# A change to a kernel

A Trainium2 kernel in raw Bass. Each change is traced through the code before it is run; then its result is given, and at the end why.

## The inputs

From the reference program:

~~~python
kernel_name = 'mk_sandwich_d1_jaxref_r8_5be1b3'
~~~

The reference program's inputs, by name, type and shape:

~~~text
L0_attn_hidden_states: float32 [2, 2048, 256]
L0_attn_ln_w: float32 [256]
L0_attn_ln_b: float32 [256]
L0_attn_W_in: float32 [256, 1288]
L0_attn_dt_bias: float32 [8]
L0_attn_A_log: float32 [8]
L0_attn_D: float32 [8]
L0_attn_norm_w: float32 [512]
L0_attn_W_out: float32 [512, 256]
L0_attn_fc1_w: float32 [256, 1024]
L0_attn_fc1_b: float32 [1024]
L0_attn_fc2_w: float32 [1024, 256]
L0_attn_fc2_b: float32 [256]
L0_ffn_gate_w: float32 [8, 256]
L0_ffn_w1: float32 [8, 176, 256]
L0_ffn_w2: float32 [8, 176, 256]
L0_ffn_w3: float32 [8, 256, 176]
L0_ffn_sw1: float32 [352, 256]
L0_ffn_sw2: float32 [352, 256]
L0_ffn_sw3: float32 [256, 352]
~~~

## The kernel

This version passes the check below. Parts that the changes do not touch are left out, as marked.

~~~python
from contextlib import ExitStack
import numpy as np
# ... lines 3 to 8 stand in the diff
ALU = mybir.AluOpType
ACT = mybir.ActivationFunctionType
AX_X = mybir.AxisListType.X
P = 128
DM = 256
KD = DM // P
NH, HD, NG, JH = 8, 64, 2, 4
DI = NH * HD
XB = NG * HD
INTER = 1024
KF = INTER // P
CH = 4
TB = CH * P
NE, EI = 8, 176
NX = NE + 2
EK = EI // 2
EPS = 1e-5
XBD = 2 * XB + NH
# ... lines 27 to 32 stand in the diff
    def __init__(self, eng, sem, per):
        self.eng, self.sem, self.per, self.base, self.n = eng, sem, per, 0, 0
    def start(self, base):
        self.base, self.n = base, 0
    def link(self, ins, carry=None):
        self.n += 1
        ins.then_inc(self.sem, 1)
        self.eng.wait_ge(self.sem, self.base + self.n)
        if carry is not None:
            self.eng.sem_inc(carry, 1)
    def mark(self, ins):
        self.n += 1
        ins.then_inc(self.sem, 1)
    def wait(self, carry=None):
        self.eng.wait_ge(self.sem, self.base + self.n)
        if carry is not None:
            self.eng.sem_inc(carry, 1)
    def end(self):
# ... lines 51 to 57 stand in the diff
    W12N = w12.shape[1]
    HT = NT // 2
    SJ = slot_tiles(x.shape[0])
# ... lines 61 to 63 left out
    with ExitStack() as ctx:
        def sb(name, shape, dt=F32):
            return ctx.enter_context(nc.sbuf_tensor(name, shape, dt))
        def bank(name):
            return ctx.enter_context(nc.psum_tensor(name, [P, 512], F32))
# ... lines 69 to 81 stand in the diff
        ident_b = sb("ident_b", [P, P], BF16)
        ident4 = sb("ident4", [P, CH, P])
        nhalf = sb("nhalf", [P, CH])
# ... lines 85 to 89 left out
        st1 = sb("st1", [P, CH, 6])
        mvb = sb("mvb", [P, CH, 2])
        mv1 = sb("mv1", [P, NT + CH, 2])
        rs1 = sb("rs1", [P, NT + CH])
# ... lines 94 to 99 stand in the diff
        sz = sb("sz", [P, CH, DI])
        mid = sb("mid", [P, 2 * KF * TB])
# ... lines 102 to 108 left out
        L = mid[:, KF * TB:].rearrange("p (h t) -> p h t", h=NH)
        xdt = sb("xdt", [P, 2, DI])
# ... lines 111 to 116 stand in the diff
        t3 = sb("t3", [P, DI])
        yg = sb("yg", [P, DI])
# ... lines 119 to 121 left out
        ub = sb("ub", [P, DM])
        o = sb("o", [P, DM])
# ... lines 124 to 133 stand in the diff
        xsT = Mf[:, DM:3 * DM].rearrange("p (a k t) -> p a k t", a=2, k=KD)
        heT = Mf[0:EK, 3 * DM:5 * DM].rearrange("p (a k t) -> p a k t", a=2, k=2)
# ... lines 136 to 142 stand in the diff
        acc = behind[:, 8 * DM:12 * DM].rearrange("p (u b d) -> p u b d", u=2, b=2)
        fT = [hsT, cT]
        RT = [sz[:].rearrange("p c d -> p (c d)")[:, q * NT * NE:(q + 1) * NT * NE] for q in range(8)]
# ... lines 146 to 161 stand in the diff
        OB = [W[0], O]
        YO = [O, Y]
        s_x, s_cs, s_rw, s_sel, s_win = sem("s_x"), sem("s_cs"), sem("s_rw"), sem("s_sel"), sem("s_win")
# ... lines 165 to 173 stand in the diff
        z_done, pt_done, cum_done, fc1_done = sem("z_done"), sem("pt_done"), sem("cum_done"), sem("fc1_done")
        bc_done, g_done, inter_done, inc_done = sem("bc_done"), sem("g_done"), sem("inter_done"), sem("inc_done")
        y_done, yt_done, o_done = sem("y_done"), sem("yt_done"), sem("o_done")
        st_ready, rs_ready, v_ready, hst_ready = sem("st_ready"), sem("rs_ready"), sem("v_ready"), sem("hst_ready")
# ... lines 178 to 181 left out
        gelu_ready, scan_done, m_ready = sem("gelu_ready"), sem("scan_done"), sem("m_ready")
# ... lines 183 to 187 left out
        zf_ready, s_zero, vf_ready, lg_done, lg_ready = sem("zf_ready"), sem("s_zero"), sem("vf_ready"), sem("lg_done"), sem("lg_ready")
# ... lines 189 to 195 stand in the diff
        phase = []
        for ph in "bde":
            phase.append({n: sem(f"{n}_{ph}") for n in (
                "xt_done", "xt_ready", "h12_done", "silu_ready", "he_ready", "het_done", "het_ready",
                "y_done", "y_used") + {"b": ("xf_ready",), "d": (), "e": ("xf_ready", "step")}[ph]})
        s_load = [sem(f"s_load{k}") for k in range(4)]
# ... lines 202 to 207 left out
        GATE = 2 * EI
# ... lines 209 to 215 left out
        def _(sp):
            sp.dma_start(cs[:], cst).then_inc(s_cs, 16)
            sp.dma_start(xa[:, 0:CH, :], x_d[:, 0:CH, :]).then_inc(s_x, 16)
            sp.wait_ge(s_x, 16)
            with sp.Fori(1, NB) as i:
                sp.dma_start(xa[:, bass.ts(i, CH), :], x_d[:, bass.ts(i, CH), :]).then_inc(s_x, 16)
                sp.wait_ge(s_x, i * 16 + 16)
                sp.sem_inc(carry, 1)
            sp.dma_start(xa[:, NT:NT + CH, :], x_d[:, 0:CH, :]).then_inc(s_x, 16)
            sp.wait_ge(zf_ready, 1)
            zr = SLOTS // P
# ... lines 227 to 232 stand in the diff
                sp.dma_start(xl[:, q, :], xs_dram[q * P:(q + 1) * P, :]).then_inc(s_load[q], 16)
            with sp.Fori(0, SJ // 4) as j:
                for q in range(4):
                    sp.wait_ge(D["xt_done"], j * 4 + q + 1)
                    sp.dma_start(xl[:, q, :], xs_d[:, bass.ds(j * 4 + q + 4, 1), :].rearrange("p s d -> p (s d)")).then_inc(s_load[q], 16)
                for q in range(4):
                    sp.wait_ge(D["y_used"], j * 4 + q + 3)
                    sp.dma_start(eo_d[:, bass.ds(j * 4 + q, 1), :].rearrange("p s d -> p (s d)"), ob[:, q, :]).then_inc(s_store[q], 16)
# ... lines 241 to 248 left out
        def _(pe):
            def x_to_v(k, bk):
                for c in range(CH):
                    mm = pe.transpose(bk[:, c * P:(c + 1) * P], v[:, c, k * P:(k + 1) * P], ident)
                mm.then_inc(vt_done, 1)
# ... lines 254 to 261 left out
            def yT(i, c):
                pe.wait_ge(ygn_ready, i * 4 + c + 1)
                bk = X[0] if c < 3 else W[2]
                for k in range(DI // P):
                    mm = pe.transpose(bk[:, k * P:(k + 1) * P], ygn[:, k * P:(k + 1) * P], ident)
                mm.then_inc(yt_done, 1)
            def out_proj(i, c):
                pe.wait_ge(ynt_ready, i * 4 + c + 1)
                for k in range(DI // P):
                    mm = pe.matmul(OB[c % 2][:, 0:DM], ynT[:, k, :], wout_s[:, k, :], start=False, stop=(k == DI // P - 1))
                mm.then_inc(o_done, 1)
# ... lines 273 to 290 stand in the diff
            xbd_of(0, 1)
            ct_of(0, 0)
            with pe.Fori(0, NB) as i:
# ... lines 294 to 299 stand in the diff
                    ct_of(i, j)
# ... lines 301 to 304 left out
                for c in range(CH):
# ... lines 306 to 316 stand in the diff
                            mm = pe.transpose(ptb[0:3 * NH, q * P:(q + 1) * P], parts[:, q, :, :].rearrange("p a h -> p (a h)"), ident_b[:])
# ... lines 318 to 323 left out
                pe.wait_ge(s_fc1, 16)
                for f in range(KF):
                    if f < 3:
# ... lines 327 to 336 stand in the diff
                        pe.wait_ge(pwd_ready, i * 3 + 3)
                    if f >= 2:
                        pe.wait_ge(scan_done, i * 8 + f - 1)
                    pe.matmul(X[(f + 1) % 2][:, :], sel_b[:, f, :], partsT[:, :, :].rearrange("p c t -> p (c t)"),
# ... lines 341 to 348 stand in the diff
                        pe.wait_ge(s_reset, i + 1)
# ... lines 350 to 359 left out
                    for g in range(NG):
                        mm = pe.matmul(X[1][g * HD:(g + 1) * HD, 0:JH * HD],
# ... lines 362 to 368 stand in the diff
                        pe.wait_ge(t2_done, i * 4 + c)
                    for h, at in ((0, 0), (1, 1), (2, 2), (3, 3), (7, 6), (6, 5), (5, 4), (4, None)):
# ... lines 371 to 374 left out
                    if c == CH - 1:
# ... lines 376 to 388 stand in the diff
                        mm = pe.matmul(OB[c % 2][:, 0:DM], gT[:, k, c * P:(c + 1) * P], fc2_s[:, k, :],
                                       start=(k == 0), stop=False)
                pe.wait_ge(hst_ready, i * 2 + 4)
# ... lines 392 to 397 left out
            def turn_block(n):
                pe.wait_ge(vf_ready, n * 4 + 4)
                for k in range(KD):
                    for c in range(CH):
                        mm = pe.transpose(X[1 - k][:, c * P:(c + 1) * P], v[:, c, k * P:(k + 1) * P], ident)
                    mm.then_inc(ft_done, 1)
            def router(n, u):
                pe.wait_ge(ft_ready, n * 2 + 2)
# ... lines 406 to 415 stand in the diff
                    turn_block(i * 2 + u + 1)
                    router(i * 2 + u, u)
            pe.wait_ge(ft_ready, (NB - 2) * 2 + 2)
# ... lines 419 to 464 left out
            def ranks():
                pe.wait_ge(mm_ready, 1)
                pe.matmul(Y[:, 0:NT * NE], cs[:, C_INCL:C_INCL + P], RT[7], start=True, stop=True).then_inc(rk_done, 1)
                pe.matmul(W[2][:, 0:NT * NE], cs[:, C_ONES:C_ONES + P], RT[7], start=True, stop=True).then_inc(rk_done, 1)
            def banks_free(S_, tiles, firsts):
                pe.wait_ge(S_["he_ready"], firsts)
                pe.wait_ge(S_["het_ready"], firsts - 1)
# ... lines 472 to 477 stand in the diff
            def expert_of(n):
                return pe.value_load(eid[0:1, bass.ds(n, 1)], min_val=0, max_val=NE - 1)
# ... lines 480 to 482 left out
            pe.wait_ge(s_load[0], 16)
            for q in range(3):
                pe.wait_ge(s_load[q], 16)
# ... lines 486 to 490 left out
                if q == 2:
# ... lines 492 to 506 stand in the diff
                    for k in range(2):
# ... lines 508 to 515 left out
            pe.wait_ge(D["xt_ready"], SJ + 3)
# ... lines 517 to 523 stand in the diff
                    dve.bn_stats(st1[:, c, :], xa[:, n * CH + c, :]).then_inc(dve_st, 1)
                dve.wait_ge(dve_st, n * 4 + 4)
                dve.sem_inc(carry, 1)
                for c in range(CH):
# ... lines 528 to 533 stand in the diff
                for c in range(CH):
                    dve.tensor_scalar(v[:, c, :], xa[:, n * CH + c, :], mv1[:, n * CH + c, 0:1], nw[:, 5, c:c + 1],
# ... lines 536 to 542 stand in the diff
                dve.tensor_copy(ident4[:, c, :], ident).then_inc(dve_init, 1)
            dve.memset(S[:], 0.0).then_inc(dve_init, 1)
            dve.memset(partsT[:, :, 0:1], 0.0).then_inc(dve_init, 1)
            dve.wait_ge(aneg_ready, 1)
            dve.tensor_scalar(a_neg[:], a_neg[:], -1.0, None, ALU.mult).then_inc(dve_init, 1)
# ... lines 548 to 556 stand in the diff
                dve.tensor_copy(xbd[:, c, :], X[c % 2][:, 0:XBD]).then_inc(xb_ready, 1)
# ... lines 558 to 565 stand in the diff
                for c in range(2, CH):
# ... lines 567 to 596 left out
                dve.wait_ge(pt_done, i + 1)
# ... lines 598 to 608 stand in the diff
                def mask(c, g):
# ... lines 610 to 615 stand in the diff
                                      W[(2 * c + g) % 2 + 1][:, :].rearrange("p (h t) -> p h t", h=JH),
                                      L[:, g * JH:(g + 1) * JH, c * P:(c + 1) * P], ALU.mult).then_inc(m_ready, 1)
                def finish_a(c):
# ... lines 619 to 623 left out
                    dve.tensor_tensor(o[:], OB[c % 2][:, 0:DM], ub[:], ALU.add).then_inc(o_used, 1)
                    dve.wait_ge(o_used, i * 4 + c + 1)
                    ch.link(dve.bn_stats(st3[:], o[:]), carry)
                    dve.bn_aggr(mv3[:], st3[:]).then_inc(st3_ready, 1)
                def finish_b(c):
# ... lines 629 to 635 stand in the diff
# ... lines 636 to 646 left out
                    for g in range(NG):
                        q = slice(g * HD, (g + 1) * HD)
                        dve.tensor_tensor(S[q, :, g * HD:(g + 1) * HD], S[q, :, g * HD:(g + 1) * HD],
                                          X[1][q, 0:JH * HD].rearrange("p (j d) -> p j d", j=JH),
                                          ALU.add).then_inc(s_ready, 1)
# ... lines 652 to 655 left out
                    dve.tensor_tensor(t2[:], t1[:], Y[:, :], ALU.add).then_inc(t2_done, 1)
                    if c > 0:
                        finish_a(c - 1)
# ... lines 659 to 708 stand in the diff
            x_to_xf(B, HT, 1, 0)
            dve.wait_ge(lg_done, NB)
            dve.tensor_copy(RT[0], W[0][:, 0:NT * NE]).then_inc(lg_ready, 1)
# ... lines 712 to 755 left out
            link(dve.tensor_tensor(te(POSA), te(Y[:, 0:NT * NE]), OFF.rearrange("p (e t) -> p t e", e=NE), ALU.add))
# ... lines 757 to 763 stand in the diff
                                          iota[:, 0:SJ].unsqueeze(2).broadcast_to([P, SJ, NE]), ALU.is_le))
# ... lines 765 to 767 left out
                dve.tensor_copy(eid[:], eidf[:]).then_inc(eid_ready, 1)
            def gate(S_, a, n):
                dve.wait_ge(S_["silu_ready"], n)
                dve.tensor_tensor(he[:, a, :], hs_[:, a, :], W[a][:, EI:2 * EI], ALU.mult).then_inc(S_["he_ready"], 1)
# ... lines 772 to 810 left out
            def mix(m, u):
# ... lines 812 to 815 left out
                c5.mark(dve.scalar_tensor_tensor(a[0], gath[:, u, 0, 0, :], w[0][0], ysh[:, bass.ds(j, 1), :].rearrange("p s d -> p (s d)"),
                                                 ALU.mult, ALU.add))
# ... lines 818 to 823 stand in the diff
                dve.scalar_tensor_tensor(a[1], gath[:, u, 1, 1, :], w[1][1], a[1], ALU.mult, ALU.add).then_inc(gath_used, 1)
# ... lines 825 to 827 left out
                c5.wait(carry)
                for b in range(2):
                    dve.bn_aggr(mv5[:, u, b, :], st4[:, b, :]).then_inc(st5_ready, 1)
# ... lines 831 to 860 left out
            finish_out(HT // 2 - 1, 0)
# ... lines 862 to 874 stand in the diff
            def take_hs(n, k):
                act.wait_ge(vt_done, n * 2 + k + 1)
                act.activation(hsT[:, k, :], X[1 - k][:, :], ACT.Identity, bias=lnb[:, k:k + 1],
# ... lines 878 to 883 stand in the diff
# ... lines 884 to 888 left out
                act.activation(bT[:], X[0][:, :], ACT.Copy).then_inc(bt_ready, 1)
                for c in range(CH):
                    act.wait_ge(z_done, i * 4 + c + 1)
# ... lines 892 to 902 left out
                def take_y(c):
                    act.wait_ge(yt_done, i * 4 + c + 1)
                    bk = X[0] if c < 3 else W[2]
# ... lines 906 to 908 left out
                for c in range(CH):
# ... lines 910 to 916 left out
# ... lines 917 to 922 stand in the diff
                    if begun:
                        act.wait_ge(lg_done, n - 1)
                    for k in range(KD):
                        act.wait_ge(ft_done, n * 2 + k + 1)
                        act.activation(fT[u][:, k, :], X[1 - k][:, :], ACT.Copy).then_inc(ft_ready, 1)
# ... lines 928 to 942 left out
            def normed(j, s):
                t = j + HT
                act.activation(xf[:, 0, s, :], xa[:, bass.ds(t, 1), :].rearrange("p s d -> p (s d)"), ACT.Identity,
                               bias=nmf[:, bass.ds(t, 1)], scale=rsf[:, bass.ds(t, 1)]).then_inc(E["xf_ready"], 1)
# ... lines 947 to 978 left out
        def _(pool):
# ... lines 980 to 985 left out
            def norm_scales(n, link):
                pool.wait_ge(st_ready, n * 4 + 4)
                pool.sem_inc(carry, 1)
# ... lines 989 to 992 left out
                pool.tensor_copy(rs1[:, bass.ts(n, CH)], nw[:, 2, :]).then_inc(rs1_ready, 1)
# ... lines 994 to 1006 stand in the diff
                    return ap.rearrange("p (g j) -> p g j", g=NG).unsqueeze(3).broadcast_to([P, NG, JH, HD])
                def steps(c):
# ... lines 1009 to 1012 left out
                    pool.tensor_tensor(heads(xw[:, c % 2, :]), heads(xdt[:, c % 2, :]), bc(pwd[:, 1, c, :]),
# ... lines 1014 to 1022 stand in the diff
                    rsqrt(pc.link, r3[:, 1:2], r3[:, 0:1], mv3[:, 1:2]).then_inc(r3_ready, 1)
                for c in range(CH):
# ... lines 1025 to 1028 left out
                    pool.tensor_tensor(heads(dx[:]), xh, bc(rw[:, R_D:R_D + NH]), ALU.mult).then_inc(dx_ready, 1)
# ... lines 1030 to 1041 left out
                    pool.sem_inc(carry, 1)
                    pc.link(pool.tensor_scalar(rr[:, 1:2], rr[:, 0:1], 1.0 / DI, EPS, ALU.mult, ALU.add))
# ... lines 1044 to 1061 stand in the diff
                return bass.IndirectOffsetOnAxis(ap=posb[:, s, k, b:b + 1].bitcast(U32), axis=0)
            def scatter_four(r, begun):
                for q in range(4):
                    j = r * 4 + q
                    if begun:
                        pool.wait_ge(s_scat[0][q], r * 32)
                        pool.wait_ge(s_scat[1][q], r * 32)
                        pool.sem_inc(carry, 1)
                    places(j, q, j + 1)
                    for b in range(2):
                        pool.wait_ge(xg_ready if b else B["xf_ready"], j + 1)
# ... lines 1073 to 1079 stand in the diff
                scatter_four(r, True)
            for landed in s_scat[0] + s_scat[1]:
                pool.wait_ge(landed, 32 * HT // 4)
            for q in range(4):
                pool.wait_ge(s_store[q], 16 * (SJ // 4))
# ... lines 1085 to 1087 left out
            def last_scales(j, u):
# ... lines 1089 to 1092 left out
                pool.tensor_tensor(r5[:, u, 1, :], r5[:, u, 0, :], nhalf[:, 0:2], ALU.pow).then_inc(r5_ready, 1)
# ... lines 1094 to 1097 left out
            with pool.Fori(0, HT // 2 - 1) as m:
# ... lines 1099 to 1106 stand in the diff
                    gather(u, 1)
            last_scales(HT - 2, 0)
            last_scales(HT - 1, 1)
def kernel(**inputs):
# ... lines 1111 to 1116 left out
    w_in = g("W_in")
# ... lines 1118 to 1120 left out
    w_in = np.concatenate([w_in[:, :o1], w_in[:, o1 + cc:], c_cols], 1)
# ... lines 1122 to 1126 left out
    w12 = np.ascontiguousarray(np.concatenate(gates, 0).T)
    w3 = np.concatenate([f("sw3").T, f("w3").transpose(0, 2, 1).reshape(NE * EI, DM)], 0)
    cols = np.concatenate([g("ln_w").reshape(KD, P).T, g("ln_b").reshape(KD, P).T,
# ... lines 1130 to 1150 left out
~~~

## The check

Each version is built for the chip and then run in the instruction-level simulator with its race detector on. The run must end, and the outputs must be finite and agree with the reference within bounds. A version can fail by a data race, a semaphore race, a deadlock, NaN or inf, wrong values, a read of memory that it has not written, or a refusal by the build. The simulator fills memory that was never written with NaN and refuses most reads of bytes that still belong to an earlier tile. The race detector takes semaphore waits and drains, with what follows from them, as order. Queue order serves between TensorE's matmuls and transposes, except in the row-tile case below; on another engine it does not order a compute instruction's write after an earlier compute instruction's read, whatever the distance. It also counts as data races, when nothing orders them, two engines on one PSUM bank and 32-partition quadrant, reads included; two matmuls from different row tiles of one tiling mode into one bank and quadrant; and two Pool instructions in which different Q7 cores both read or both write the same 16 partitions, the cores being counted from each operand's start partition. A wait on an engine's compute instruction covers its earlier compute instructions. Most reads of SBUF or PSUM bytes last written under another tensor's name are refused, padding included.

## Change 1, to the kernel above

~~~diff
--- before.py
+++ after.py
@@ -3,6 +3,7 @@
 import concourse.bass as bass
 from concourse import mybir
 F32 = mybir.dt.float32
+F32R = mybir.dt.float32r
 BF16 = mybir.dt.bfloat16
 I32 = mybir.dt.int32
 U32 = mybir.dt.uint32
@@ -27,6 +28,8 @@
 A_MIN = -200.0
 C_ID, C_INCL, C_AFTER, C_ONES, C_IOTA, C_FIRST, C_COLS, C_KEEP = 0, 128, 256, 384, 512, 640, 648, 664
 NC_C = 672
+HIGH = -(1 << 12)
+WEIGHT_SPLITS = 3
 R_DTB, R_ALOG, R_D, R_FB = 0, 8, 16, 24
 NC_R = 24 + DM
 class Chain:
@@ -51,7 +54,7 @@
         assert self.n == self.per, self.n
 def slot_tiles(tokens):
     most = (2 * tokens + NE * (P - 1)) // P
-    return -(-most // 4) * 4
+    return -(-most // 8) * 8
 def build(nc, x, w_in, w_out, fc1, fc2, w12, w3, cst, rows, sel, out):
     NT = x.shape[0] // P
     NB = NT // CH
@@ -69,13 +72,33 @@
         def sem(name):
             return ctx.enter_context(nc.semaphore(name))
         xa = sb("xa", [P, NT + CH, DM])
-        win_s = sb("win_s", [P, KD, 2 * DI + XBD])
+        win_s = sb("win_s", [P, KD, XBD + P])
         late = sb("late", [P, 2 * NX * DM])
-        fc1_s = late[:, 0:KD * INTER].rearrange("p (k n) -> p k n", k=KD)
-        fc2_s = late[:, KD * INTER:KD * INTER + KF * DM].rearrange("p (k n) -> p k n", k=KF)
-        wout_s = late[:, KD * INTER + KF * DM:].rearrange("p (k n) -> p k n", k=DI // P)
+        fc2_s = late[:, 0:KF * DM].rearrange("p (k n) -> p k n", k=KF)
+        wout_s = late[:, KF * DM:KF * DM + DI // P * DM].rearrange("p (k n) -> p k n", k=DI // P)
         w3_s = late[0:EK, :].rearrange("p (k n) -> p k n", k=2 * NX)
+        SPLIT = [TB, DI, DI - P, INTER]
+        with nc.sbuf_tensor("split_s", [P, 2 * KD * sum(SPLIT)], F32R) as split_s:
+            at = [2 * KD * sum(SPLIT[:q]) for q in range(len(SPLIT) + 1)]
+            hr, z_r, c_r, fc1_r = (split_s[:, at[q]:at[q + 1]].rearrange("p (a k n) -> p a k n", a=2, k=KD)
+                                   for q in range(len(SPLIT)))
         w12_s = sb("w12_s", [P, KD, W12N])
+        xf = sb("xf", [P, 2, 4, DM])
+        rsm = sb("rsm", [P, 4, NT])
+        cw = sb("cw", [P, 2, NT])
+        posf = sb("posf", [P, 2, NT])
+        pos = sb("pos", [P, 2, NT + 2], I32)
+        tl = sb("tl", [P, 5, NE])
+        eidf = sb("eidf", [P, SJ + 4])
+        eid = sb("eid", [P, SJ + 4], I32)
+        posb = sb("posb", [P, 4, 2, 2], I32)
+        nmf = sb("nmf", [P, NT + CH])
+        st4 = sb("st4", [P, 2, 6])
+        mv5 = sb("mv5", [P, 2, 2, 2])
+        r5 = sb("r5", [P, 2, 2, 2])
+        taken = KD * W12N + 8 * DM + 10 * NT + 4 + 5 * NE + 2 * (SJ + 4) + 16 + NT + CH + 12 + 16
+        split_rest = sb("split_rest", [P, at[-1] - taken])
+        gate_s = sb("gate_s", [P, KD, NE])
         cs = sb("cs", [P, NC_C])
         rw = sb("rw", [P, NC_R])
         sel_b = sb("sel_b", [3 * NH, NH, P], BF16)
@@ -94,6 +117,7 @@
         nw = sb("nw", [P, 6, CH])
         v = sb("v", [P, CH, DM])
         hsT = sb("hsT", [P, KD, TB])
+        high = sb("high", [P, 1], I32)
         xbd = sb("xbd", [P, CH, XBD])
         cT = sb("cT", [P, JH, TB])
         bT = sb("bT", [P, TB])
@@ -111,6 +135,14 @@
         xw = sb("xw", [P, 2, DI])
         dx = sb("dx", [P, DI])
         M = sb("M", [P, 2, NH, P])
+        raw = mid[:, KF * TB:KF * TB + KD * sum(SPLIT[1:])]
+        made = mid[:, NH * P:NH * P + KD * (SPLIT[1] + SPLIT[2])]
+        two = lambda ap: ap.rearrange("p (k n) -> p k n", k=KD)
+        z_w, c_w, fc1_w = (two(raw[:, o:o + KD * n]) for o, n in (
+            (0, DI), (KD * DI, DI - P), (KD * (2 * DI - P), INTER)))
+        weight_splits = [(z_w, two(made[:, 0:KD * DI]), z_r), (c_w, two(made[:, KD * DI:]), c_r),
+                         (fc1_w, two(M[:].rearrange("p a h t -> p (a h t)")), fc1_r)]
+        hs_made = M[:, 0].rearrange("p h t -> p (h t)").rearrange("p (k n) -> p k n", k=KD)
         S = sb("S", [P, JH, P])
         t1 = sb("t1", [P, DI])
         t2 = sb("t2", [P, DI])
@@ -124,10 +156,12 @@
         st3 = sb("st3", [P, 6])
         mv3 = sb("mv3", [P, 2])
         r3 = sb("r3", [P, 2])
-        mvf = sb("mvf", [P, NT + CH, 2])
-        rsf = sb("rsf", [P, NT + CH])
-        nmf = sb("nmf", [P, NT + CH])
-        posb = sb("posb", [P, 4, 2, 2], I32)
+        stf = sb("stf", [P, CH, 6])
+        mvg = sb("mvg", [P, CH, 2])
+        nf = sb("nf", [P, 2, CH])
+        mvf_all = sb("mvf_all", [P, CH + NT + CH, 2])
+        rsf_all = sb("rsf_all", [P, CH + NT + CH])
+        mvf, rsf = mvf_all[:, CH:, :], rsf_all[:, CH:]
         zero = sb("zero", [P, 1, DM])
         Mf = M[:].rearrange("p a h t -> p (a h t)")
         xfT = Mf[:, 0:DM].rearrange("p (k t) -> p k t", k=KD)
@@ -136,7 +170,6 @@
         hs_ = Mf[:, 5 * DM:5 * DM + 2 * EI].rearrange("p (a n) -> p a n", a=2)
         he = Mf[:, 5 * DM + 2 * EI:5 * DM + 4 * EI].rearrange("p (a n) -> p a n", a=2)
         ysh = mid[:, 0:HT * DM].rearrange("p (t d) -> p t d", t=HT)
-        xf = win_s[:].rearrange("p k n -> p (k n)")[:, 0:8 * DM].rearrange("p (b s d) -> p b s d", b=2, s=4)
         behind = mid[:, KF * TB:]
         xl = behind[:, 0:4 * DM].rearrange("p (s d) -> p s d", s=4)
         ob = behind[:, 4 * DM:8 * DM].rearrange("p (s d) -> p s d", s=4)
@@ -146,16 +179,6 @@
         RC = [cT[:].rearrange("p c d -> p (c d)")[:, q * NT * NE:(q + 1) * NT * NE] for q in range(5)]
         gath = cT[:].rearrange("p c d -> p (c d)")[:, 0:8 * DM].rearrange("p (u b k d) -> p u b k d", u=2, b=2, k=2)
         grid = cT[:].rearrange("p c d -> p (c d)")[:, 5 * NT * NE:5 * NT * NE + SJ * NE]
-        rsm = sb("rsm", [P, 4, NT])
-        cw = sb("cw", [P, 2, NT])
-        posf = sb("posf", [P, 2, NT])
-        pos = sb("pos", [P, 2, NT], I32)
-        tl = sb("tl", [P, 5, NE])
-        eidf = sb("eidf", [P, SJ + 4])
-        eid = sb("eid", [P, SJ + 4], I32)
-        st4 = sb("st4", [P, 2, 6])
-        mv5 = sb("mv5", [P, 2, 2, 2])
-        r5 = sb("r5", [P, 2, 2, 2])
         W = [bank(f"W{k}") for k in range(3)]
         X = [bank(f"X{k}") for k in range(2)]
         Y, I, O = bank("Y"), bank("I"), bank("O")
@@ -165,9 +188,9 @@
         s_fc1, s_fc2, s_wout, s_w12, s_w3 = sem("s_fc1"), sem("s_fc2"), sem("s_wout"), sem("s_w12"), sem("s_w3")
         s_out = sem("s_out")
         dve_step, pool_step = sem("dve_step"), sem("pool_step")
-        dve_step2, pool_step2 = sem("dve_step2"), sem("pool_step2")
         consts_ready, aneg_ready, dve_init, pool_init = sem("consts_ready"), sem("aneg_ready"), sem("dve_init"), sem("pool_init")
         mv_ready = sem("mv_ready")
+        made_ready, lo_ready, hi_ready = sem("made_ready"), sem("lo_ready"), sem("hi_ready")
         carry = sem("carry")
         dve_st, pool_norm, rs1_ready, dx_ready = sem("dve_st"), sem("pool_norm"), sem("rs1_ready"), sem("dx_ready")
         vt_done, xb_done, ct_done, bt_done = sem("vt_done"), sem("xb_done"), sem("ct_done"), sem("bt_done")
@@ -189,7 +212,7 @@
         ft_done, ft_ready, mx_ready, ex_ready, mm_ready = sem("ft_done"), sem("ft_ready"), sem("mx_ready"), sem("ex_ready"), sem("mm_ready")
         stf_ready, rsf_ready, mvf_ready, rk_done, pos_ready, eid_ready = (
             sem("stf_ready"), sem("rsf_ready"), sem("mvf_ready"), sem("rk_done"), sem("pos_ready"), sem("eid_ready"))
-        dve_route, dve_eid, dve_st2, rsn_ready = sem("dve_route"), sem("dve_eid"), sem("dve_st2"), sem("rsn_ready")
+        dve_route, dve_eid = sem("dve_route"), sem("dve_eid")
         posb_ready, ve5_ready, xg_ready = sem("posb_ready"), sem("ve5_ready"), sem("xg_ready")
         nmf_ready = sem("nmf_ready")
         s_scat = [[sem(f"s_scat{b}{q}") for q in range(4)] for b in range(2)]
@@ -227,6 +250,9 @@
             sp.dma_start(xs_dram.rearrange("(p r) d -> p r d", p=P), zero[:].broadcast_to([P, zr, DM])).then_inc(s_zero, 16)
             sp.wait_ge(o_done, NB * CH)
             sp.dma_start(w3_s, w3.rearrange("(k p) n -> p k n", p=EK)).then_inc(s_w3, 16)
+            sp.wait_ge(lo_ready, NB + WEIGHT_SPLITS + 1)
+            sp.wait_ge(hi_ready, NB + WEIGHT_SPLITS + 1)
+            sp.dma_start(w12_s[:], w12.rearrange("(k p) n -> p k n", p=P)).then_inc(s_w12, 16)
             for landed in s_scat[0] + s_scat[1]:
                 sp.wait_ge(landed, 32 * HT // 4)
             for q in range(4):
@@ -273,18 +299,29 @@
             def xbd_of(n, c):
                 for k in range(KD):
                     mm = pe.matmul(X[c % 2][:, 0:XBD], hsT[:, k, c * P:(c + 1) * P],
-                                   win_s[:, k, DI:DI + XBD], start=(k == 0), stop=(k == KD - 1))
+                                   win_s[:, k, 0:XBD], start=(k == 0), stop=(k == KD - 1))
                 mm.then_inc(xb_done, 1)
+            def three(bk, pairs):
+                for k, (a, a_lo, b, b_lo) in enumerate(pairs):
+                    pe.matmul(bk[:, :], a, b, start=(k == 0), stop=False)
+                    pe.matmul(bk[:, :], a_lo, b, start=False, stop=False)
+                    mm = pe.matmul(bk[:, :], a, b_lo, start=False, stop=(k == KD - 1))
+                return mm
+            def by_weights(w, n):
+                return [(w[:, 0, k, n], w[:, 1, k, n], hr[:, 0, k, :], hr[:, 1, k, :]) for k in range(KD)]
             def ct_of(n, j):
+                if j > 0:
+                    three(W[j % 3], by_weights(c_r, slice((j - 1) * P, j * P))).then_inc(ct_done, 1)
+                    return
                 for k in range(KD):
-                    mm = pe.matmul(W[j % 3][:, :], win_s[:, k, DI + XBD + j * P:DI + XBD + (j + 1) * P],
+                    mm = pe.matmul(W[j % 3][:, :], win_s[:, k, XBD:XBD + P],
                                    hsT[:, k, :], start=(k == 0), stop=(k == KD - 1))
                 mm.then_inc(ct_done, 1)
             pe.wait_ge(s_cs, 16)
             pe.wait_ge(v_ready, CH)
             x_to_v(0, X[1])
             x_to_v(1, X[0])
-            pe.wait_ge(s_win, 16)
+            pe.wait_ge(s_win, 48)
             pe.wait_ge(consts_ready, 1)
             pe.wait_ge(hst_ready, 2)
             xbd_of(0, 0)
@@ -294,6 +331,8 @@
                 for c in range(2, CH):
                     pe.wait_ge(xb_ready, i * 4 + c - 1)
                     xbd_of(i, c)
+                pe.wait_ge(lo_ready, i + WEIGHT_SPLITS + 1)
+                pe.wait_ge(hi_ready, i + WEIGHT_SPLITS + 1)
                 for j in range(1, JH):
                     if j == 3:
                         pe.wait_ge(ct_ready, i * 4 + 1)
@@ -306,11 +345,10 @@
                     pe.wait_ge(ct_ready, i * 4 + min(c + 2, 4))
                     if c == 3:
                         pe.wait_ge(sz_ready, i * 4 + 1)
-                    for k in range(KD):
-                        mm = pe.matmul(W[(c + 1) % 3][:, :], hsT[:, k, c * P:(c + 1) * P], win_s[:, k, 0:DI],
-                                       start=(k == 0), stop=(k == KD - 1))
-                    mm.then_inc(z_done, 1)
-                    if c == 1:
+                    t = slice(c * P, (c + 1) * P)
+                    three(W[(c + 1) % 3], [(hr[:, 0, k, t], hr[:, 1, k, t], z_r[:, 0, k, :], z_r[:, 1, k, :])
+                                           for k in range(KD)]).then_inc(z_done, 1)
+                    if c == 2:
                         pe.wait_ge(parts_ready, i + 1)
                         ptb = X[1][:, :].bitcast(BF16)
                         for q in range(CH):
@@ -327,10 +365,7 @@
                         pe.wait_ge(sz_ready, i * 4 + f + 2)
                     else:
                         pe.wait_ge(gelu_ready, i * 8 + f - 2)
-                    for k in range(KD):
-                        mm = pe.matmul(W[(f + 2) % 3][:, :], fc1_s[:, k, f * P:(f + 1) * P], hsT[:, k, :],
-                                       start=(k == 0), stop=(k == KD - 1))
-                    mm.then_inc(fc1_done, 1)
+                    three(W[(f + 2) % 3], by_weights(fc1_r, slice(f * P, (f + 1) * P))).then_inc(fc1_done, 1)
                     if f == 0:
                         pe.wait_ge(pt_ready, i + 1)
                     if f == 1:
@@ -341,8 +376,9 @@
                               start=True, stop=True).then_inc(bc_done, 1)
                 pe.wait_ge(s_fc2, 16)
                 pe.wait_ge(s_wout, 16)
-                pe.wait_ge(gelu_ready, i * 8 + 8)
+                pe.wait_ge(gelu_ready, i * 8 + 6)
                 scores(i, 0, 0)
+                pe.wait_ge(gelu_ready, i * 8 + 7)
                 scores(i, 0, 1)
                 for c in range(CH):
                     if c == 0:
@@ -362,7 +398,7 @@
                                        xbd[:, c, XB + g * HD:XB + (g + 1) * HD],
                                        xw[:, c % 2, g * JH * HD:(g + 1) * JH * HD], start=True, stop=True)
                     mm.then_inc(inc_done, 1)
-                    if c > 0:
+                    if c == CH - 1:
                         yT(i, c - 1)
                     pe.wait_ge(m_ready, i * 8 + 2 * c + 2)
                     if c > 0:
@@ -376,13 +412,17 @@
                         pe.wait_ge(v_ready, i * 4 + 8)
                         pe.wait_ge(s_ready, i * 8 + 8)
                         x_to_v(0, X[1])
-                    if c > 0:
                         out_proj(i, c - 1)
-                    if c < CH - 1:
+                        x_to_v(1, X[0])
+                    else:
+                        if c > 0:
+                            yT(i, c - 1)
                         scores(i, c + 1, 0)
                         scores(i, c + 1, 1)
-                    else:
-                        x_to_v(1, X[0])
+                        if c > 0:
+                            out_proj(i, c - 1)
+                    if c == 0:
+                        pe.wait_ge(gelu_ready, i * 8 + 8)
                     if c >= 2:
                         pe.wait_ge(o_used, i * 4 + c - 1)
                     for k in range(KF):
@@ -406,10 +446,10 @@
                 for c in range(CH):
                     for k in range(KD):
                         mm = pe.matmul(W[0][:, bass.ds((n * CH + c) * NE, NE)], fT[u][:, k, c * P:(c + 1) * P],
-                                       w12_s[:, k, GATE:GATE + NE], start=(k == 0), stop=(k == KD - 1))
+                                       gate_s[:, k, :], start=(k == 0), stop=(k == KD - 1))
                 mm.then_inc(lg_done, 1)
             turn_block(0)
-            pe.wait_ge(s_w12, 16)
+            pe.wait_ge(s_sel, 32)
             with pe.Fori(0, NB // 2 - 1) as i:
                 for u in range(2):
                     pe.wait_ge(ft_ready, (i * 2 + u) * 2 + 2)
@@ -472,6 +512,7 @@
                 pe.wait_ge(S_["y_used"], tiles + 2)
             pe.wait_ge(lg_ready, 1)
             pe.wait_ge(s_w3, 16)
+            pe.wait_ge(s_w12, 16)
             shared(B, ranks)
             banks_free(B, HT, 2 * HT + 2)
             pe.wait_ge(B["xt_ready"], HT + 2)
@@ -492,15 +533,16 @@
                     pe.wait_ge(D["he_ready"], 1)
                 eid_first(e, q)
             turn(D, 1, 0)
-            with pe.Fori(0, SJ // 4) as j:
-                for q in range(4):
-                    n = j * 4 + q
-                    e = expert_of(n)
-                    pe.wait_ge(s_load[(q + 3) % 4], j * 16 + (32 if q + 3 >= 4 else 16))
+            with pe.Fori(0, SJ // 8) as j:
+                es = {}
+                for q in range(8):
+                    n = j * 8 + q
+                    e = es[q] if q in es else expert_of(n)
+                    e3 = es[q + 3] = expert_of(n + 3)
+                    pe.wait_ge(s_load[(q + 3) % 4], j * 32 + 16 * ((q + 3) // 4 + 1))
                     for k in range(KD):
                         mm = pe.transpose(I[:, k * P:(k + 1) * P], xl[:, (q + 3) % 4, k * P:(k + 1) * P], ident)
                     mm.then_inc(D["xt_done"], 1)
-                    e3 = expert_of(n + 3)
                     pe.wait_ge(D["het_ready"], n + 1)
                     turn(D, n + 2, (q + 1) % 2)
                     pe.wait_ge(D["y_used"], n + 1)
@@ -517,7 +559,7 @@
             shared(E)
         @block.vector
         def _(dve):
-            ch = Chain(dve, dve_step, 33)
+            ch = Chain(dve, dve_step, 37)
             def norm(i, n):
                 dve.wait_ge(s_x, n * 16 + 16)
                 for c in range(CH):
@@ -528,6 +570,11 @@
                     dve.bn_aggr(mvb[:, c, :], st1[:, c, :]).then_inc(st_ready, 1)
                 dve.wait_ge(st_ready, n * 4 + 4)
                 dve.tensor_copy(mv1[:, bass.ts(n, CH), :], mvb[:]).then_inc(mv_ready, 1)
+            def second_stats(n):
+                for c in range(CH):
+                    dve.bn_aggr(mvg[:, c, :], stf[:, c, :]).then_inc(stf_ready, 1)
+                dve.wait_ge(stf_ready, n * 4 + 4)
+                dve.tensor_copy(mvf_all[:, bass.ds(n * CH, CH), :], mvg[:]).then_inc(mvf_ready, 1)
             def norm_out(n):
                 dve.wait_ge(mv_ready, n + 1)
                 dve.wait_ge(rs_ready, n + 1)
@@ -536,7 +583,7 @@
                                       ALU.subtract, ALU.mult).then_inc(v_ready, 1)
             norm(0, 0)
             dve.wait_ge(s_cs, 16)
-            dve.wait_ge(s_sel, 16)
+            dve.wait_ge(s_sel, 32)
             dve.tensor_copy(sel_b[:, :, :].rearrange("p h m -> p (h m)"), sel_f).then_inc(dve_init, 1)
             dve.tensor_copy(ident_b[:], ident).then_inc(dve_init, 1)
             for c in range(CH):
@@ -548,9 +595,11 @@
             dve.tensor_scalar(keep[:], cs[:, C_KEEP:C_KEEP + NB], -1.0, None, ALU.mult).then_inc(dve_init, 1)
             dve.memset(mvf[:, NT:, :], 0.0).then_inc(dve_init, 1)
             dve.memset(rsf[:, NT:], 0.0).then_inc(dve_init, 1)
+            dve.memset(high[:], HIGH).then_inc(dve_init, 1)
+            dve.memset(stf[:], 1.0).then_inc(dve_init, 1)
             dve.memset(zero[:], 0.0).then_inc(zf_ready, 1)
-            dve.wait_ge(dve_init, 12)
-            dve.memset(rsm[:, 0, 0:1], 0.0).then_inc(consts_ready, 1)
+            dve.wait_ge(dve_init, 14)
+            dve.memset(st3[:, 0:1], 0.0).then_inc(consts_ready, 1)
             norm_out(0)
             def take_xbd(n, c):
                 dve.wait_ge(xb_done, n * 4 + c + 1)
@@ -558,8 +607,20 @@
             def take_ct(n, j):
                 dve.wait_ge(ct_done, n * 4 + j + 1)
                 dve.tensor_copy(cT[:, j, :], W[j % 3][:, :]).then_inc(ct_ready, 1)
+            def split(src, made, parts_, n):
+                cols = src.shape[2]
+                dve.tensor_tensor(made.bitcast(I32), src.bitcast(I32), high[:].unsqueeze(2).broadcast_to([P, KD, cols]),
+                                  ALU.bitwise_and).then_inc(made_ready, 1)
+                dve.wait_ge(made_ready, n + 1)
+                dve.tensor_tensor(parts_[:, 1], src, made, ALU.subtract).then_inc(lo_ready, 1)
+            for n in range(WEIGHT_SPLITS):
+                dve.wait_ge(*((s_fc1, 16) if n == 2 else (s_win, 48)))
+                split(*weight_splits[n], n)
             take_xbd(0, 0)
             take_xbd(0, 1)
+            dve.wait_ge(hst_ready, 2)
+            dve.wait_ge(hi_ready, WEIGHT_SPLITS)
+            split(hsT[:], hs_made, hr, WEIGHT_SPLITS)
             take_ct(0, 0)
             with dve.Fori(0, NB) as i:
                 ch.start(i * ch.per)
@@ -598,11 +659,11 @@
                 ptv = X[1][:, :].bitcast(BF16)[0:3 * NH, 0:TB].rearrange("p (c t) -> p c t", c=CH)
                 dve.tensor_copy(partsT[:, :, 1:P], ptv[:, :, 1:P]).then_inc(pt_ready, 1)
                 norm(i, i + 1)
+                second_stats(i)
                 for h in range(NH):
                     dve.wait_ge(bc_done, i * 8 + h + 1)
                     dve.tensor_tensor_scan(L[:, h, :], X[(h + 1) % 2][:, :], ident4[:, :, :].rearrange("p c t -> p (c t)"),
                                            0.0, ALU.mult, ALU.add).then_inc(scan_done, 1)
-                norm_out(i + 1)
                 dve.tensor_tensor(S[:].bitcast(I32).rearrange("p j m -> p (j m)"), S[:].bitcast(I32).rearrange("p j m -> p (j m)"),
                                   keep[:, bass.ds(i, 1)].broadcast_to([P, JH * P]),
                                   ALU.bitwise_and).then_inc(s_reset, 1)
@@ -610,6 +671,7 @@
                     dve.wait_ge(g_done, i * 8 + 2 * c + g + 1)
                     if c == 0 and g == 0:
                         dve.wait_ge(scan_done, i * 8 + 8)
+                        dve.wait_ge(hi_ready, i + WEIGHT_SPLITS + 1)
                     if c >= 2:
                         dve.wait_ge(y_done, i * 4 + c - 1)
                     dve.tensor_tensor(M[:, c % 2, g * JH:(g + 1) * JH, :],
@@ -629,7 +691,8 @@
                     t = i * CH + c
                     dve.wait_ge(r3_ready, i * 4 + c + 1)
                     ch.link(dve.tensor_scalar(ub[:], o[:], mv3[:, 0:1], r3[:, 1:2], ALU.subtract, ALU.mult))
-                    ch.link(dve.tensor_tensor(xa[:, t, :], xa[:, t, :], ub[:], ALU.add))
+                    ch.link(dve.tensor_tensor(xa[:, t, :], xa[:, t, :], ub[:], ALU.add), carry)
+                    ch.link(dve.bn_stats(stf[:, c, :], xa[:, t, :]))
                 mask(0, 0)
                 mask(0, 1)
                 for c in range(CH):
@@ -659,50 +722,35 @@
                     if c < CH - 1:
                         mask(c + 1, 0)
                         mask(c + 1, 1)
-                    if c > 0:
+                    if c == 0:
+                        norm_out(i + 1)
+                    else:
                         finish_b(c - 1)
                 take_xbd(i + 1, 0)
                 take_xbd(i + 1, 1)
+                dve.wait_ge(hst_ready, i * 2 + 4)
+                split(hsT[:], hs_made, hr, i + WEIGHT_SPLITS + 1)
                 take_ct(i + 1, 0)
                 finish_a(CH - 1)
                 finish_b(CH - 1)
                 ch.end()
             for S_ in phase:
                 dve.sem_inc(S_["y_used"], 2)
-            cf = Chain(dve, dve_step2, CH)
-            def tile_stats(n):
-                for c in range(CH):
-                    dve.bn_stats(st1[:, c, :], xa[:, n * CH + c, :]).then_inc(dve_st2, 1)
-            def block_stats(n):
-                cf.start(n * cf.per)
-                dve.wait_ge(dve_st2, n * 4 + 4)
-                dve.sem_inc(carry, 1)
-                for c in range(CH):
-                    cf.link(dve.bn_aggr(mvb[:, c, :], st1[:, c, :]), carry)
-                dve.tensor_copy(mvf[:, bass.ds(n * CH, CH), :], mvb[:]).then_inc(mvf_ready, 1)
-                dve.wait_ge(mvf_ready, n + 1)
-                dve.sem_inc(stf_ready, 1)
+            second_stats(NB)
             def normed(n):
-                dve.wait_ge(rsf_ready, n + 1)
+                dve.wait_ge(rsf_ready, n + 2)
                 for c in range(CH):
                     t = n * CH + c
                     dve.tensor_scalar(v[:, c, :], xa[:, t, :], mvf[:, t, 0:1], rsf[:, bass.ds(t, 1)],
                                       ALU.subtract, ALU.mult).then_inc(vf_ready, 1)
-            tile_stats(0)
-            block_stats(0)
-            tile_stats(1)
             normed(0)
-            block_stats(1)
-            with dve.Fori(1, NB - 1) as i:
-                tile_stats(i + 1)
+            with dve.Fori(1, NB) as i:
                 dve.wait_ge(ft_done, i * 2)
                 normed(i)
-                block_stats(i + 1)
-            dve.wait_ge(ft_done, NB * 2 - 2)
-            normed(NB - 1)
             def x_to_xf(S_, t, b, s):
                 dve.tensor_scalar(xf[:, b, s, :], xa[:, t, :], mvf[:, t, 0:1], rsf[:, bass.ds(t, 1)],
                                   ALU.subtract, ALU.mult).then_inc(xg_ready if b else S_["xf_ready"], 1)
+            dve.wait_ge(mvf_ready, NB + 1)
             dve.scalar_tensor_tensor(nmf[:], mvf[:, :, 0], -1.0, rsf[:], ALU.mult, ALU.mult).then_inc(nmf_ready, 1)
             x_to_xf(B, 0, 0, 0)
             x_to_xf(B, 1, 0, 1)
@@ -757,7 +805,8 @@
             for k, mark in enumerate((OH0, OH1)):
                 link(dve.tensor_tensor(KY, mark, POSA, ALU.mult))
                 link(dve.tensor_reduce(posf[:, k, :], te(KY), AX_X, ALU.add))
-            dve.tensor_copy(pos[:], posf[:]).then_inc(pos_ready, 1)
+            dve.tensor_copy(pos[:, :, 0:NT], posf[:]).then_inc(pos_ready, 1)
+            dve.memset(pos[:, :, NT:], 0).then_inc(pos_ready, 1)
             def tile_experts():
                 gj = grid.rearrange("p (j e) -> p j e", e=NE)
                 ce.link(dve.tensor_tensor(gj, ends.unsqueeze(1).broadcast_to([P, SJ, NE]),
@@ -818,6 +867,9 @@
                 dve.wait_ge(s_gath[u][1], m * 32 + 32)
                 dve.wait_ge(E["y_done"], j + 1)
                 dve.scalar_tensor_tensor(a[1], gath[:, u, 1, 0, :], w[1][0], YO[u][:, 0:DM], ALU.mult, ALU.add).then_inc(E["y_used"], 1)
+                for b in range(2):
+                    dve.tensor_copy(posb[:, u, :, b], pos[:, :, bass.ds(j + 2 + b * HT, 1)].rearrange("p k o -> p (k o)")
+                                    ).then_inc(posb_ready, 1)
                 c5.wait()
                 dve.scalar_tensor_tensor(a[0], gath[:, u, 0, 1, :], w[0][1], a[0], ALU.mult, ALU.add).then_inc(gath_used, 1)
                 dve.wait_ge(E["y_used"], j + 3)
@@ -862,13 +914,16 @@
             finish_out(HT // 2 - 1, 1)
         @block.scalar
         def _(act):
-            act.dma_start(win_s[:], w_in.rearrange("(k p) n -> p k n", p=P)).then_inc(s_win, 16)
+            win_d = w_in.rearrange("(k p) n -> p k n", p=P)
+            act.dma_start(z_w, win_d[:, :, 0:DI]).then_inc(s_win, 16)
+            act.dma_start(win_s[:], win_d[:, :, DI:DI + XBD + P]).then_inc(s_win, 16)
+            act.dma_start(c_w, win_d[:, :, DI + XBD + P:]).then_inc(s_win, 16)
             act.dma_start(rw[:], rows.broadcast_to([P, NC_R])).then_inc(s_rw, 16)
             act.dma_start(sel_f, sel).then_inc(s_sel, 16)
-            act.dma_start(fc1_s, fc1.rearrange("(k p) n -> p k n", p=P)).then_inc(s_fc1, 16)
+            act.dma_start(gate_s[:], w12.rearrange("(k p) n -> p k n", p=P)[:, :, GATE:GATE + NE]).then_inc(s_sel, 16)
+            act.dma_start(fc1_w, fc1.rearrange("(k p) n -> p k n", p=P)).then_inc(s_fc1, 16)
             act.dma_start(fc2_s, fc2.rearrange("(k p) n -> p k n", p=P)).then_inc(s_fc2, 16)
             act.dma_start(wout_s, w_out.rearrange("(k p) n -> p k n", p=P)).then_inc(s_wout, 16)
-            act.dma_start(w12_s[:], w12.rearrange("(k p) n -> p k n", p=P)).then_inc(s_w12, 16)
             act.wait_ge(s_rw, 16)
             act.activation(a_neg[:], rw[:, R_ALOG:R_ALOG + NH], ACT.Exp).then_inc(aneg_ready, 1)
             act.wait_ge(s_cs, 16)
@@ -878,6 +933,13 @@
                                scale=lnw[:, k:k + 1]).then_inc(hst_ready, 1)
             take_hs(0, 0)
             take_hs(0, 1)
+            def take_high(made, dst, n):
+                act.wait_ge(lo_ready, n + 1)
+                act.activation(dst, made, ACT.Copy).then_inc(hi_ready, 1)
+            for n in range(WEIGHT_SPLITS):
+                _, made, parts_r = weight_splits[n]
+                take_high(made, parts_r[:, 0], n)
+            take_high(hs_made, hr[:, 0], WEIGHT_SPLITS)
             with act.Fori(0, NB) as i:
                 act.wait_ge(na_ready, i + 1)
                 act.activation(dtw[:, 2, :, :], dtw[:, 1, :, :], ACT.Exp).then_inc(e_ready, 1)
@@ -917,6 +979,7 @@
                     act.wait_ge(rr_ready, i * 4 + c + 1)
                     act.activation(ygn[:], yg[:], ACT.Copy, scale=rr[:, 3:4]).then_inc(ygn_ready, 1)
                 take_y(CH - 1)
+                take_high(hs_made, hr[:, 0], i + WEIGHT_SPLITS + 1)
             def two_blocks(i, begun):
                 for u in range(2):
                     n = i * 2 + u
@@ -994,13 +1057,19 @@
                 link(rsqrt(link, nw[:, 4, :], nw[:, 1, :], nw[:, 3, :], CH))
                 pool.wait_ge(rs1_ready, n + 1)
                 pool.tensor_tensor(nw[:, 5, :], nw[:, 4, :], nw[:, 2, :], ALU.mult).then_inc(rs_ready, 1)
+            def second_scales(n, link):
+                pool.wait_ge(stf_ready, n * 4 + 4)
+                pool.sem_inc(carry, 1)
+                link(pool.tensor_scalar(nf[:, 0, :], mvg[:, :, 1], EPS, 1.0, ALU.add, ALU.mult))
+                link(pool.tensor_tensor(nf[:, 1, :], nf[:, 0, :], nhalf[:], ALU.pow), carry)
+                pool.tensor_copy(rsf_all[:, bass.ds(n * CH, CH)], nf[:, 1, :]).then_inc(rsf_ready, 1)
             PN = 7
-            pn = Chain(pool, pool_norm, PN)
+            pn = Chain(pool, pool_norm, PN + 2)
             norm_scales(0, pn.link)
             pool.wait_ge(s_rw, 16)
             with pool.Fori(0, NB) as i:
                 pc.start(i * pc.per)
-                pn.start(i * PN + PN)
+                pn.start(i * pn.per + PN)
                 def heads(ap):
                     return ap.rearrange("p (g j d) -> p g j d", g=NG, j=JH)
                 def bc(ap):
@@ -1014,9 +1083,10 @@
                                        ALU.mult).then_inc(xw_ready, 1)
                 pool.wait_ge(dt_ready, i + 1)
                 norm_scales(i + 1, pn.link)
-                pn.end()
                 steps(0)
                 steps(1)
+                second_scales(i, pn.link)
+                pn.end()
                 def finish(c):
                     pool.wait_ge(st3_ready, i * 4 + c + 1)
                     pool.sem_inc(carry, 1)
@@ -1044,18 +1114,10 @@
                     pool.tensor_tensor(rr[:, 3:4], rr[:, 1:2], nhalf[:, 0:1], ALU.pow).then_inc(rr_ready, 1)
                 finish(CH - 1)
                 pc.end()
-            cf = Chain(pool, pool_step2, 1)
-            with pool.Fori(0, NB) as i:
-                cf.start(i * cf.per)
-                pool.wait_ge(stf_ready, i + 1)
-                pool.sem_inc(carry, 1)
-                cf.link(pool.tensor_scalar(nw[:, 0, :], mvb[:, :, 1], EPS, 1.0, ALU.add, ALU.mult))
-                pool.tensor_tensor(nw[:, 1, :], nw[:, 0, :], nhalf[:], ALU.pow).then_inc(rsn_ready, 1)
-                pool.wait_ge(rsn_ready, i + 1)
-                pool.sem_inc(carry, 1)
-                pool.tensor_copy(rsf[:, bass.ts(i, CH)], nw[:, 1, :]).then_inc(rsf_ready, 1)
+            pn.start(NB * pn.per + PN)
+            second_scales(NB, pn.link)
             def places(j, s, n):
-                pool.tensor_copy(posb[:, s], pos[:].rearrange("p k (b t) -> p k b t", b=2)[:, :, :, bass.ds(j, 1)].rearrange("p k b o -> p k (b o)")
+                pool.tensor_copy(posb[:, s], pos[:, :, 0:NT].rearrange("p k (b t) -> p k b t", b=2)[:, :, :, bass.ds(j, 1)].rearrange("p k b o -> p k (b o)")
                                  ).then_inc(posb_ready, 1)
                 pool.wait_ge(posb_ready, n)
             def place(s, b, k):
@@ -1073,7 +1135,7 @@
                         pool.sem_inc(carry, 1)
                         for k in range(2):
                             pool.indirect_dma_start(xs_dram, place(q, b, k), xf[:, b, q, :], None).then_inc(s_scat[b][q], 16)
-            pool.wait_ge(pos_ready, 1)
+            pool.wait_ge(pos_ready, 2)
             pool.wait_ge(s_zero, 16)
             scatter_four(0, False)
             with pool.Fori(1, HT // 4) as r:
@@ -1099,8 +1161,7 @@
                 for u in range(2):
                     j = m * 2 + u
                     pool.wait_ge(gath_used, j * 2 + 2)
-                    pool.sem_inc(carry, 1)
-                    places(j + 2, u, j + HT + 3)
+                    pool.wait_ge(posb_ready, HT + 2 + j * 2 + 2)
                     pool.sem_inc(carry, 1)
                     gather(u, 0)
                     last_scales(j, u)
~~~

### Trace

1. Hunks in order.
   - Constants: F32R, HIGH = -4096, WEIGHT_SPLITS = 3. `slot_tiles` rounds to 8.
   - Buffers: `win_s` shrinks to 392 columns and fc1 leaves `late`. `split_s` (F32R) is allocated and released, then `w12_s`, `xf`, `rsm`, `pos`, `eid`, `posb`, `nmf`, `r5` and others take its bytes. `gate_s`, `high`, `stf`, `mvg`, `nf`, `mvf_all`, `rsf_all` are new.
   - Semaphores: `made_ready`, `lo_ready`, `hi_ready` added; four removed.
   - SP: the w12 load moves after the block loop.
   - PE: `three`, late transposes, new gelu waits, reordered yT/scores/out_proj, expert loop by 8.
   - DVE: `split`, `second_stats`, later `norm_out`, chain 37, posb copies.
   - ACT: split loads and `take_high`. Pool: `second_scales`, gather waits.

2. Are the shapes right? SPLIT = 512, 512, 384, 1024, sum 2432, so `at[-1]` = 2·2·2432 = 9728 floats. The raw weights take 2·1920 = 3840 from `mid` column 4096, ending at 7936 of 8192. `made` spans 1024 to 2816, and the fc1 copy needs 2048, exactly M. `hs_made` is 1024, half of M. The load columns are z 0:512, then 392, then the last 384; `c_r` slice (j-1)·P fits.

3. Overlay. RT's eight slices of NT·NE fill `sz` (2048) if NT = 32, so SJ = 72. w3 has 20 chunks of 88 rows, which suggests W12N = 3528, though its building lines are left out. `taken` is then 7056+2048+320+4+40+152+16+36+12+16 = 9700, and `split_rest` is 28. Per-tensor padding only adds, so `gate_s` starts past the split bytes. The full SBUF total cannot be formed, since declarations are left out.

4. Does an overlaid name get written while split data lives? The consts_ready memset moved from `rsm` to `st3`. The other overlaid names have printed writers only in the routing or expert part. hr, z_r and c_r lie in columns 0:5632, under `w12_s`. SP waits o_done NB·CH (PE's split reads finished) and both `lo_ready` and `hi_ready` at NB+4, the full counts. `xf` and the small tensors lie over fc1_r, whose reads precede the last o_done that DVE's finish uses. PE waits `s_w12` 16 before `shared(B)`. The gate product reads `gate_s` under s_sel 32.

5. Shared DMA semaphores: `s_win` receives 48 and `s_sel` 32, and every printed wait asks the full count, so partial completions cannot pass one.

6. Split prologue. dve_init: sel_b, ident_b, four ident4, S, partsT, a_neg, keep, mvf, rsf make 12, plus high and stf make 14, as waited. Split 0 is ANDed, `made_ready` 1 is waited, then it is subtracted. ACT copies after `lo_ready` n+1. Could the hs split overwrite M while fc1's copy is read? `dve.wait_ge(hi_ready, WEIGHT_SPLITS)` stands before it, and implies lo 3 as well. `sel_f`'s place is left out.
   The AND is int32 on all operands with a broadcast [P,1,1] view, and raw-bit mode is exact for it by the Trainium skill's scalar-operand page. F32R outputs come from DVE and ACT writes, and both matmul operands are F32R.

7. Split in loop trip i. DVE waits hst_ready 2i+4. ACT's take_hs needs vt_done, from transposes PE issued after its reads of hr and of M[:,0] at c=2; PE completes in order. So M[:,0] and hr are free. The next mask(0,0) waits hi_ready i+4 (trip 0: 4, the prologue's hs copy). ACT rewrites hsT only after it waited on `lo_ready`, which covers DVE's reads. ACT's take_high follows take_y(3), and DVE's split needs nothing after it, so no cycle forms. Gelu later writes `mid` over `made`; that needs fc1_done, and PE waited hi and lo first.

8. PSUM. scores(0,0) goes to W[1], scores(0,1) to W[2]. fc1 f=5 uses W[1], f=6 W[2], f=7 W[0]. gelu 6 and 7 free W[1] and W[2], while gelu 8 guards fc2 into W[0] at c=0. These are separate banks, so no collision. yT(c-1) into X[0]: the previous contents were released by the ynt_ready wait of out_proj(c-2), or for c=1 by ygn_ready, after the scans. At c=3 out_proj(2) precedes x_to_v(1, X[0]), so ACT has read X[0]. scores(c+1) follows the m_ready 2c+2 wait. The p-transposes into X[1] moved to c=2 with their parts_ready wait; parts do not depend on z by the printed lines.

9. Cycle through the new order? DVE at c waits o_done for c-1 in finish_a. PE issues yT(c-1), scores, out_proj(c-1) without needing mask(c+1). norm_out at c=0 needs Pool's rs_ready, which precedes Pool's c loop; PE wants v_ready only at c=3.

10. Second stats. Trip 0 reads stf set to 1.0 and writes the dummy first four columns; trip i writes block i-1, and the final call with n=NB the last block. mvg rewrite: Pool's read precedes its r3_ready increments, which finish_b waited for, and DVE's own copy is covered by later links. Chain: four extra bn_stats links give 33+4 = 37. Pool: 7+2 = 9 per trip, base 9i+7, final 9NB+7. rsf_ready n+2 matches one dummy. mvf for the last block: normed(i) waits ft_done 2i, which rests on vf_ready of normed(i-1), a DVE instruction after the copy.

11. Expert loop: tile n+3 is load ordinal 2j+(q+3)//4+1 of its slot, so 32j+16((q+3)//4+1) is right. Largest eid index 64+7+3 = 74, below 76. The parities survive q up to 7; the left-out body lines are not judged.

12. posb: Pool adds HT, then 2; DVE adds 2 per j. Pool waits HT+4+2j. Could mixed increments race? DVE's follow a landed gather, thus all Pool ones, and DVE's are in order. Does the copy overwrite offsets in use? The s_gath[u][1] wait is printed just above; the one for b=0 stands among left-out lines, before gath[:,u,0] is consumed. Largest pos index is (HT-1)+2+HT = NT+1, inside NT+2, and zeroed; Pool waits pos_ready 2.

13. Numerics: the kept part has 11 mantissa bits, and only the low·low product is dropped, so errors stay near fp32 level.

14. No fault follows from the printed lines. The riskiest new access is the w12 load over hr, closed by the SP waits on o_done, `lo_ready` and `hi_ready`. Residual risk is the unseen SBUF total and the lifetime of the released `split_s`. The forecast is a pass.

Verdict before the run: it passes the check (chance of passing: 77 in 100).

### Result

The version failed with a semaphore race.

~~~text
SemaphoreRace: DVE (I-2944) increments semaphore 195:posb_ready from 18 to 19 and is not ordered after Pool (I-4233)'s wait for it >= 18, which can be met by Pool (I-4230) (incremented it to 18) and also by this update: on hardware the wait may pass after either.
~~~

## Trying a fix

The message sets the DVE step of `posb_ready` from 18 to 19 against a Pool wait for 18 that Pool's own step should meet. With NT = 32, HT is 16: the scatter's `places` calls give 16 steps, and the likely left-out prologue of two more gives 17 and 18. The new DVE copy in `mix` for j = 0 waits only for `s_gath[0]`, the gather of u = 0. That gather can land before Pool's second prologue `places`, so the DVE step is ordered after neither the wait nor the 18th increment. The moved `.then_inc(posb_ready, 1)` set this off. A repair must keep DVE's steps out of Pool's count. A semaphore of their own does so without holding DVE back; a DVE wait for HT + 2 would also order them.

~~~diff
--- before.py
+++ after.py
@@ -215,4 +215,5 @@
         dve_route, dve_eid = sem("dve_route"), sem("dve_eid")
         posb_ready, ve5_ready, xg_ready = sem("posb_ready"), sem("ve5_ready"), sem("xg_ready")
+        posb_next = sem("posb_next")
         nmf_ready = sem("nmf_ready")
         s_scat = [[sem(f"s_scat{b}{q}") for q in range(4)] for b in range(2)]
@@ -870,5 +871,5 @@
                 for b in range(2):
                     dve.tensor_copy(posb[:, u, :, b], pos[:, :, bass.ds(j + 2 + b * HT, 1)].rearrange("p k o -> p (k o)")
-                                    ).then_inc(posb_ready, 1)
+                                    ).then_inc(posb_next, 1)
                 c5.wait()
                 dve.scalar_tensor_tensor(a[0], gath[:, u, 0, 1, :], w[0][1], a[0], ALU.mult, ALU.add).then_inc(gath_used, 1)
@@ -1162,5 +1163,5 @@
                     j = m * 2 + u
                     pool.wait_ge(gath_used, j * 2 + 2)
-                    pool.wait_ge(posb_ready, HT + 2 + j * 2 + 2)
+                    pool.wait_ge(posb_next, j * 2 + 2)
                     pool.sem_inc(carry, 1)
                     gather(u, 0)
~~~

`posb_ready` is now stepped by Pool alone, and `posb_next` by DVE alone, twice per `mix`, so Pool's wait for 2j + 2 counts exactly both copies. The later `c5.wait(carry)` likely orders the next `mix` after them. The change removed four semaphores and added three, so one more restores the passing kernel's number. The remaining risk is a fault later in the last phase, such as a race on the `posb` bytes or a wrong value, that this stop hid. Chance of passing: 84 in 100.

The patched version passed the check.

The run confirms that giving DVE its own semaphore cures the race, and no order is added between the engines; it was not run on a chip. It gives up one semaphore. "waits only for `s_gath[0]`" is false, since `E["y_done"]` is waited too; "The moved" increment is new; and "must keep DVE's steps out" fails, as ordering them also serves. The prologue and what `c5.wait(carry)` covers were guesses at left-out lines.

## Why change 1 failed

An increment that a wait does not count is safe when it is ordered after the wait, or after the increments that the wait counted. The message reports an update that is after neither. Before the change, Pool alone incremented `posb_ready`, and each `places` waited for its own count, so no other engine could supply it.

On a chip the Trainium skill's GPSIMD page says that an instruction's completion gates whatever waits on its semaphore and does not hold back the next Pool instruction; whether an early pass would let the gather use stale offsets is not shown here. DVE would have to finish waiting for gathers and a matmul before one small Pool copy completes. That is unlikely, and not run.

The trace in hindsight. Step 12 asked the right question, "Could mixed increments race?", and closed it falsely with "DVE's follow a landed gather, thus all Pool ones". For m = 0, u = 0 the landed gathers are slot 0's, which imply the `places` for slot 0 and not the one for slot 1.

The printed removed line `places(j + 2, u, j + HT + 3)` starts at HT + 3 for j = 0, so two single-slot `places` precede the loop, each ending in its own wait. That the second precedes slot 0's gathers was assumed without a printed line, and the step never tested DVE's first increment against the wait for HT + 2.

The value NT = 32 supposed in step 3 gives HT = 16, which agrees with the reported count. The buffer sums in steps 2 and 3 recount correctly. Step 14's forecast of a pass fell with step 12. It ranked the w12 load as riskiest, while the fault was the new second incrementer of an existing semaphore.

To carry over. When a change makes a second engine increment an existing semaphore, take each wait on it that leaves some of the new increments uncounted, above all the last before the hand-over. Show that the new engine's first uncounted increment follows that wait itself, or the increments it counts, slot by slot, and not merely some earlier gather.
